# A change to a kernel

A Trainium2 kernel in raw Bass. Each change is traced through the code before it is run; then its result is given, and at the end why.

## The inputs

From the reference program:

~~~python
kernel_name = 'mk_conv_preact_d1_conv_nhwc128_6d1b78'
_drawn_inputs = setup_inputs
def setup_inputs(seed: int = 0):
    np.random.seed(seed)
    _w = jnp.asarray
    def _rec_inputs():
        import jax
        import jax.numpy as jnp
        _gk = jax.random.key(seed)
        x = -0.000125 + 0.9999 * jax.random.normal(jax.random.fold_in(_gk, 1), (16, 64, 256, 128), jnp.float32)
        return x
    x = _rec_inputs()
    def _L0_conv_setup():
        import jax, jax.numpy as jnp
        import numpy as np
        NUM_HEAD = 2
        key = jax.random.key(seed)
        k1, k2, k3 = jax.random.split(key, 3)
        B, G, L, C = (16, 64, 256, 128)
        x = jax.random.normal(k1, (B, G, L, C), dtype=jnp.float32)
        W_qkv = jax.random.normal(k2, (3 * C, C), dtype=jnp.float32) * C ** (-0.5)
        b_qkv = jax.random.normal(k3, (3 * C,), dtype=jnp.float32) * 0.02
        return {'x': x, 'W_qkv': W_qkv, 'b_qkv': b_qkv}
    _L0_conv_all = _L0_conv_setup()
    _L0_conv_in = {k: v for k, v in _L0_conv_all.items() if k in ('W_qkv', 'b_qkv', )}
    del _L0_conv_all
    return {
        "x": x,
        "L0_conv_W_qkv": _L0_conv_in["W_qkv"],
        "L0_conv_b_qkv": _L0_conv_in["b_qkv"],
    }
def setup_inputs(seed=0):
    import zlib
    import numpy as np
    out = dict(_drawn_inputs(seed))
    spreads = {}
    factors = {}
    for name, (base, spread) in spreads.items():
        noise = np.random.default_rng([zlib.crc32(name.encode()), seed]).standard_normal(out[name].shape)
        drawn = base * np.exp(spread * noise) if base else spread * noise
        out[name] = jnp.asarray(drawn.astype(out[name].dtype))
    for name, factor in factors.items():
        out[name] = (out[name] * factor).astype(out[name].dtype)
    return out
~~~

## The kernel

This version passes the check below. Lines that stand in the diff are not repeated here, as marked.

~~~python
import math
from contextlib import ExitStack
import concourse.bass as bass
from concourse import mybir
F32 = mybir.dt.float32
F32R = mybir.dt.float32r
F16 = mybir.dt.float16
I32 = mybir.dt.int32
ALU = mybir.AluOpType
ACT = mybir.ActivationFunctionType
AX = mybir.AxisListType
P = 128
UNROLL = 4
P_SCALE = 2.0 ** 15
V_TOP = 2.0 ** 14
EPS = 1e-5
def groupnorm_attention(nc: bass.Bass, x: bass.AP, w: bass.AP, b: bass.AP, out: bass.AP):
    IMAGES, ROWS, TOK, C = x.shape
    HEADS, GROUPS = 2, 32
    HC = C // HEADS
    GC = C // GROUPS
    J = TOK // P
    BLOCKS = IMAGES * ROWS
    LAST = BLOCKS - 1
    SCALE = 1.0 / math.sqrt(C)
# ... lines 26 to 42 stand in the diff
        def bank(name):
            return ctx.enter_context(nc.psum_tensor(name, [P, 512], F32))
        def sem(name):
# ... lines 46 to 78 stand in the diff
        st = sb("st", [P, 6, GROUPS])
        dev = sb("dev", [P, GROUPS, 2])
        wide = sb("wide", [P, 2, GROUPS, GC])
        norm = sb("norm", [P, 2, 2])
        mean_of = sb("mean_of", [P, P])
        var_of = sb("var_of", [P, P])
# ... lines 85 to 118 stand in the diff
        stat_mm = sem("stat_mm")
        w_loaded = sem("w_loaded")
# ... lines 121 to 150 stand in the diff
                sp.dma_start(b_in[:, t:t + 1], b[t * P:(t + 1) * P].rearrange("(d a) -> d a", a=1)).then_inc(w_loaded, 16)
# ... lines 152 to 300 stand in the diff
                if part == 0:
                    pe.wait_ge(stat_step, n + MEANS_READY)
                    pe.matmul(o_bank[:, STAT_AT:STAT_AT + GROUPS], mean_of[:, :], st[:, 0, :],
                              start=True, stop=True).then_inc(stat_mm, 1)
                elif part == 1:
                    pe.wait_ge(stat_step, n + SQUARES_READY)
                    pe.matmul(o_bank[:, STAT_AT:STAT_AT + GROUPS], var_of[:, :], st[:, 3, :], start=True, stop=True)
                    pe.transpose(o_bank[:, STAT_AT + GROUPS:STAT_AT + GROUPS + P],
                                 wide[:, 0, :, :].rearrange("p g c -> p (g c)"), ident[:, :]).then_inc(stat_mm, 1)
                else:
# ... lines 311 to 433 stand in the diff
                             ).then_inc(bn_done, 1)
            def measure_first(part, group):
                ins = dve.bn_stats(first_bn[:, group, 2 * part:2 * part + 2, :].rearrange("p a b -> p (a b)"),
                                   image[:, 0, part * LB:(part + 1) * LB, :].rearrange(
                                       "p r (j c) -> p (r j) c", j=J)[:, :, group * GC:(group + 1) * GC])
                if part == LOADS - 1:
                    ins.then_inc(bn_done, 1)
            def statistics(n, images, par, k, parts, bn, dev):
                if k > 1:
                    dve.wait_ge(stat_step, n + (k - 1))
                if k == 1:
                    dve.wait_ge(bn_done, (images + 1) * GROUPS)
                    ins = dve.tensor_reduce(st[:, 0, :], bn[:, :, :, 1], AX.X, ALU.add)
                elif k == 2:
                    dve.wait_ge(stat_mm, images * 3 + 1)
                    ins = dve.tensor_scalar(st[:, 1, :], o_bank[:, STAT_AT:STAT_AT + GROUPS], 2.0 / parts, None, ALU.mult)
                elif k == 3:
                    ins = dve.tensor_tensor(dev[:, :, :], bn[:, :, :, 1],
                                            st[:, 1, :].unsqueeze(2).broadcast_to([P, GROUPS, parts]), ALU.subtract)
                elif k == 4:
                    ins = dve.tensor_tensor(dev[:, :, :], dev[:, :, :], dev[:, :, :], ALU.mult)
                elif k == 5:
                    ins = dve.scalar_tensor_tensor(out=dev[:, :, :], in0=dev[:, :, :], scalar=HALF_COUNT * 2.0 / parts,
                                                   in1=bn[:, :, :, 2], op0=ALU.mult, op1=ALU.add)
                elif k == 6:
                    ins = dve.tensor_reduce(st[:, 3, :], dev[:, :, :], AX.X, ALU.add)
                elif k == 7:
                    ins = dve.tensor_scalar(wide[:, 0, :, :], st[:, 1, :].unsqueeze(2).broadcast_to([P, GROUPS, GC]),
                                            -1.0, None, ALU.mult)
                elif k == 8:
                    dve.wait_ge(stat_mm, images * 3 + 2)
                    ins = dve.tensor_scalar(st[:, 4, :], o_bank[:, STAT_AT:STAT_AT + GROUPS], EPS, None, ALU.add)
                elif k == 9:
                    ins = dve.tensor_copy(norm[:, par, 0:1], o_bank[:, STAT_AT + GROUPS:STAT_AT + GROUPS + 1])
                elif k == 10:
                    ins = dve.tensor_scalar(st[:, 2, :].bitcast(I32), st[:, 4, :].bitcast(I32), 1, None,
                                            ALU.logical_shift_right)
                elif k == 11:
                    ins = dve.tensor_scalar(st[:, 5, :].bitcast(I32), st[:, 2, :].bitcast(I32), -1.0,
                                            float(0x5F3759DF), ALU.mult, ALU.add)
                elif k in (12, 15, 18):
                    ins = dve.tensor_tensor(st[:, 2, :], st[:, 5, :], st[:, 5, :], ALU.mult)
                elif k in (13, 16, 19):
                    ins = dve.scalar_tensor_tensor(out=st[:, 2, :], in0=st[:, 2, :], scalar=-0.5,
                                                   in1=st[:, 4, :], op0=ALU.mult, op1=ALU.mult)
                elif k in (14, 17, 20):
                    ins = dve.scalar_tensor_tensor(out=st[:, 5, :], in0=st[:, 2, :], scalar=1.5,
                                                   in1=st[:, 5, :], op0=ALU.add, op1=ALU.mult)
                elif k == 21:
                    ins = dve.tensor_copy(wide[:, 1, :, :], st[:, 5, :].unsqueeze(2).broadcast_to([P, GROUPS, GC]))
# ... lines 484 to 497 stand in the diff
                n[0] += 1
# ... lines 499 to 527 stand in the diff
                    measure_first(part, group)
# ... lines 529 to 587 stand in the diff
            pool.wait_ge(const_done, 3)
            pool.affine_select(out=ident[:, :], in_=ident[:, :], compare_op=ALU.not_equal, fill=1.0, base=0,
                               pattern=[[-1, P]], channel_multiplier=1).then_inc(const_done, 1)
# ... lines 591 to 601 stand in the diff
    import numpy as _np
    import concourse.bacc as _bacc
    from concourse import mybir as _mybir
    from concourse.bass_utils import run_bass_kernel_spmd as _run
    nc = _bacc.Bacc("TRN2", target_bir_lowering=False, num_devices=1)
    arrays, args = {}, []
    for name in _INS:
        a = _np.ascontiguousarray(inputs[name])
        arrays[f"in_{name}_dram"] = a
        args.append(nc.dram_tensor(f"in_{name}_dram", a.shape, _mybir.dt.from_np(a.dtype), kind="ExternalInput").ap())
    shape = inputs["x"].shape
    args.append(nc.dram_tensor("out_0_dram", shape, _mybir.dt.float32, kind="ExternalOutput").ap())
    groupnorm_attention(nc, *args)
    r = _run(nc, [arrays], core_ids=[0])
    return r.results[0]["out_0_dram"]
~~~

## The check

Each version is built for the chip and then run in the instruction-level simulator with its race detector on. The run must end, and the outputs must be finite and agree with the reference within bounds. A version can fail by a data race, a semaphore race, a deadlock, NaN or inf, wrong values, a read of memory that it has not written, or a refusal by the build. The simulator fills memory that was never written with NaN and refuses most reads of bytes that still belong to an earlier tile.

## Change 1, to the kernel above

~~~diff
--- before.py
+++ after.py
@@ -26,17 +26,18 @@
     NORM_COUNT = ROWS * TOK * GC
     HALF_COUNT = ROWS * J * GC // 2
     assert C == P and J == 2 and ROWS * J * GC == 512 and BLOCKS % UNROLL == 0
-    PAIRS = ROWS // 2
     FINISH = 12
     STATS_FROM = ROWS - FINISH - GROUPS
     assert STATS_FROM % UNROLL == 0 and FINISH % UNROLL == 0
     X_AHEAD = 2
-    MEASURE = "measure"
+    MEASURE, LOAD = "measure", "load"
     LOADS = 4
-    assert LOADS * UNROLL <= STATS_FROM
     LB = ROWS // LOADS
+    SETTLE = UNROLL
+    assert SETTLE + LOADS * UNROLL <= STATS_FROM
+    QK, PAIR = HEADS * J * TOK, HEADS * J * J
     x_img = x.rearrange("n r (p j) c -> n p r (j c)", j=J)
-    out_pairs = out.rearrange("n (k r) (p j) c -> (n k) p r (j c)", r=2, j=J)
+    out_rows = out.rearrange("n r (p j) c -> (n r) p (j c)", j=J)
     with ExitStack() as ctx:
         def sb(name, shape, dt=F32):
             return ctx.enter_context(nc.sbuf_tensor(name, shape, dt))
@@ -46,33 +47,31 @@
             return ctx.enter_context(nc.semaphore(name))
         image = sb("image", [P, 2, ROWS, J * C])
         x_ring = sb("x_ring", [P, 4, J * C])
-        xb_ring = sb("xb_ring", [P, 4, J * C])
         y_ring = sb("y_ring", [P, 4, J * C])
-        xc_hi = sb("xc_hi", [P, 2, TOK], F32R)
-        xc_lo = sb("xc_lo", [P, 2, TOK], F32R)
-        qk_hi = sb("qk_hi", [P, 2, 2, TOK], F32R)
-        qk_lo = sb("qk_lo", [P, 2, 2, TOK], F32R)
-        prob = sb("prob", [P, 2, HEADS, J, TOK])
-        p_hi = sb("p_hi", [P, 2, HEADS, J * TOK], F16)
-        p_lo = sb("p_lo", [P, 2, HEADS, J * TOK], F16)
-        v_full = sb("v_full", [P, 2, J, HEADS, HC])
+        xc = sb("xc", [P, 4, TOK])
+        qk = sb("qk", [P, 2, 2, TOK])
+        prob = sb("prob", [P, 2, QK])
+        p_hi = sb("p_hi", [P, 2, QK], F16)
+        p_lo = sb("p_lo", [P, 2, QK], F16)
+        pt_hi = sb("pt_hi", [P, 4, PAIR, P], F16)
+        pt_lo = sb("pt_lo", [P, 4, PAIR, P], F16)
         v_hi = sb("v_hi", [P, 4, J, HEADS, HC + 1], F16)
         v_lo = sb("v_lo", [P, 4, J, HEADS, HC + 1], F16)
         neg_max = sb("neg_max", [P, 2, HEADS, J])
         rsum = sb("rsum", [P, 2, J * HEADS])
         o_norm = sb("o_norm", [P, 2, J * HEADS, HC])
-        o_back = sb("o_back", [P, 2, J * HEADS * HC])
         ident = sb("ident", [P, P])
         w_in = sb("w_in", [P, 3, C])
         b_in = sb("b_in", [P, 3])
         w_t = sb("w_t", [P, 3, C])
-        w_norm = sb("w_norm", [P, 3, C])
-        w_hi = sb("w_hi", [P, 2, 3, C], F32R)
-        w_lo = sb("w_lo", [P, 2, 3, C], F32R)
-        v_bound = sb("v_bound", [P, 4])
+        w_norm = sb("w_norm", [P, 2, 3, C])
+        bound = sb("bound", [P, 3])
+        v_scale = sb("v_scale", [P, 4])
         spread = sb("spread", [P, 2, P])
-        v_back = sb("v_back", [P, J, C])
-        v_bias = sb("v_bias", [P, J, C])
+        vb_row = sb("vb_row", [P, C])
+        vb_hi = sb("vb_hi", [P, C], F16)
+        vb_split = sb("vb_split", [P, C], F16)
+        half_ones = sb("half_ones", [P, P], F16)
         bn = sb("bn", [P, GROUPS, 2, 3])
         first_bn = sb("first_bn", [P, GROUPS, 2 * LOADS, 3])
         first_dev = sb("first_dev", [P, GROUPS, 2 * LOADS])
@@ -85,34 +84,30 @@
         xt_bank = bank("xt_bank")
         qk_bank = bank("qk_bank")
         v_bank = bank("v_bank")
-        s_bank = [bank(f"s_bank{h}") for h in range(HEADS)]
-        t_bank = [bank(f"t_bank{h}") for h in range(HEADS)]
+        s_bank = [[bank(f"s_bank{m}{h}") for h in range(HEADS)] for m in range(2)]
         o_bank = bank("o_bank")
         o_view = o_bank[:, 0:J * HEADS * (HC + 1)].rearrange("p (a c) -> p a c", c=HC + 1)
         first_in = [sem(f"first_in{i}") for i in range(LOADS)]
         loaded = [sem(f"loaded{i}") for i in range(2)]
         ring_in = [sem(f"ring_in{i}") for i in range(2)]
         stored = [sem(f"stored{i}") for i in range(2)]
+        hi_in = [sem(f"hi_in{i}") for i in range(2)]
+        lo_in = [sem(f"lo_in{i}") for i in range(2)]
         xt_done = sem("xt_done")
-        xhi_done = sem("xhi_done")
-        xlo_done = sem("xlo_done")
-        xb_done = sem("xb_done")
+        xc_done = sem("xc_done")
         qk_done = sem("qk_done")
-        qkhi_done = sem("qkhi_done")
-        qklo_done = sem("qklo_done")
+        qkc_done = sem("qkc_done")
         v_done = sem("v_done")
         vhi_done = sem("vhi_done")
         vlo_done = sem("vlo_done")
         s_done = sem("s_done")
         max_done = [sem(f"max_done{h}") for h in range(HEADS)]
-        exp_done = [sem(f"exp_done{h}") for h in range(HEADS)]
-        t_done = [sem(f"t_done{h}") for h in range(HEADS)]
-        phi_done = [sem(f"phi_done{h}") for h in range(HEADS)]
-        plo_done = [sem(f"plo_done{h}") for h in range(HEADS)]
+        exp_done = sem("exp_done")
+        phi_done = sem("phi_done")
+        plo_done = sem("plo_done")
         pv_done = sem("pv_done")
         rsum_done = sem("rsum_done")
         o_done = sem("o_done")
-        back_done = sem("back_done")
         y_done = sem("y_done")
         bn_done = sem("bn_done")
         stat_step = sem("stat_step")
@@ -121,30 +116,93 @@
         const_done = sem("const_done")
         setup_dve = sem("setup_dve")
         setup_pe = sem("setup_pe")
-        STAT_STEPS = 25
+        waited = sem("waited")
+        STAT_STEPS = 23
         MEANS_READY, SQUARES_READY, RSTD_READY = 1, 7, 21
         STAT_AT = J * HEADS * (HC + 1)
         STAT_MM_AT = (0, 2, 6)
         STAT_OPS_AT = {0: ((1,),), 1: ((2,), (3,), (4,), (5,)), 2: ((6,), (7,)), 3: ((8, 9), (10,), (11,), (12,)),
                        4: ((13,), (14,), (15,), (16,)), 5: ((17,), (18,), (19,), (20,)), 6: ((21,),),
-                       7: ((22,), (23,), (24,), (25,))}
+                       7: ((22,), (23,))}
         block = ctx.enter_context(nc.Block())
         def known_below(base, n):
             return isinstance(base, int) and base < n
+        def landed(base, v):
+            return base * 8 + 16 * (v // 2 + 1)
+        def wait_apart(eng, what, count):
+            eng.wait_ge(what, count).then_inc(waited, 1)
+        def schedule(eng, order, share=None):
+            def step(base, first_row, u, par, row=None, what=None):
+                def run(lead, stage, *head):
+                    v = u + lead
+                    if isinstance(base, int) and not 0 <= base + v <= LAST:
+                        return
+                    if row is None:
+                        at = (par, first_row + v)
+                    else:
+                        at = (par if 0 <= row + lead < ROWS else 1 - par, (row + lead) % ROWS)
+                    stage(*head, base, v, at)
+                def next_image(place):
+                    if what is not None and (place == MEASURE) == (what[0] == MEASURE):
+                        share(base, u, par, what, place)
+                order(run, next_image)
+            def run_image(img, par, first, last):
+                g = img * ROWS
+                start = SETTLE
+                if first:
+                    start = 2 * UNROLL
+                    for i in range(-2 * UNROLL, start):
+                        step(i // UNROLL * UNROLL, i // UNROLL * UNROLL, i % UNROLL, par, None,
+                             (LOAD, img + 1, 0) if i == UNROLL else None)
+                else:
+                    for i in range(SETTLE):
+                        step(g + i // UNROLL * UNROLL, 0, i % UNROLL, par, i)
+                with eng.Fori(0, (STATS_FROM - start) // UNROLL) as t:
+                    for u in range(UNROLL):
+                        step(t * UNROLL + g + start, t * UNROLL + start, u, par, None,
+                             (LOAD, img + 1, t + (start - SETTLE) // UNROLL) if u == 0 and not last else None)
+                with eng.Fori(0, GROUPS // UNROLL) as t:
+                    for u in range(UNROLL):
+                        step(t * UNROLL + g + STATS_FROM, t * UNROLL + STATS_FROM, u, par, None,
+                             None if last else (MEASURE, img + 1, t * UNROLL + u))
+                for i in range(FINISH):
+                    row = ROWS - FINISH + i
+                    step(g + row // UNROLL * UNROLL, 0, row % UNROLL, par, row,
+                         None if last else ("finish", img + 1, i))
+                if last:
+                    for i in range(2 * UNROLL):
+                        step(g + ROWS + i // UNROLL * UNROLL, 0, i % UNROLL, par, ROWS + i)
+            run_image(0, 0, True, False)
+            with eng.Fori(0, IMAGES // 2 - 1) as q:
+                for s in range(2):
+                    run_image(q * 2 + (1 + s), 1 - s, False, False)
+            run_image(IMAGES - 1, (IMAGES - 1) % 2, False, True)
         @block.sync
         def _(sp):
-            def load_image(img, part, parity):
-                rows = bass.ds(part * LB, LB)
-                sp.dma_start(image[:, parity, rows, :], x_img[img, :, rows, :]).then_inc(loaded[parity], 16)
-            def refill(g0, row0, parity, k):
-                if not known_below(g0, UNROLL):
-                    sp.wait_ge(xt_done, g0 + (2 * k + 2 - 4))
-                    sp.wait_ge(xb_done, g0 + (2 * k + 2 - 4))
-                sp.dma_start(x_ring[:, 2 * k:2 * k + 2, :],
-                             image[:, parity, bass.ds(row0 + 2 * k, 2), :]).then_inc(ring_in[k], 16)
-            def store(g0, pair0, k):
-                sp.wait_ge(y_done, g0 + (2 * k + 2))
-                sp.dma_start(out_pairs[bass.ds(pair0 + k, 1)].rearrange("a p r c -> (a p) r c"),
+            def refill(base, v, at):
+                par, row = at
+                if v % 2:
+                    return
+                k = v % 4 // 2
+                if known_below(base, 2 - v):
+                    sp.wait_ge(first_in[0], 16)
+                if not known_below(base, 4 - v):
+                    sp.wait_ge(xt_done, base + (v - 2))
+                sp.dma_start(x_ring[:, 2 * k:2 * k + 2, :], image[:, par, bass.ds(row, 2), :]).then_inc(ring_in[k], 16)
+            def transpose_high(base, v, at):
+                if not known_below(base, 4 - v):
+                    wait_apart(sp, pv_done, base + (v - 3))
+                wait_apart(sp, phi_done, base + (v + 1))
+                sp.dma_start_transpose(pt_hi[:, v % 4, :, :], p_hi[:, v % 2, :]).then_inc(hi_in[v % 2], 16)
+            def transpose_low(base, v, at):
+                wait_apart(sp, plo_done, base + (v + 1))
+                sp.dma_start_transpose(pt_lo[:, v % 4, :, :], p_lo[:, v % 2, :]).then_inc(lo_in[v % 2], 16)
+            def store(base, v, at):
+                if v % 2:
+                    return
+                k = v % 4 // 2
+                sp.wait_ge(y_done, base + (v + 2))
+                sp.dma_start(out_rows[bass.ds(base + v, 2)].rearrange("r p c -> p r c"),
                              y_ring[:, 2 * k:2 * k + 2, :]).then_inc(stored[k], 16)
             sp.dma_start(w_in[:, :, :], w.rearrange("(t d) c -> d t c", d=P)).then_inc(w_loaded, 16)
             for t in range(3):
@@ -152,149 +210,65 @@
             for part in range(LOADS):
                 sp.dma_start(image[:, 0, part * LB:(part + 1) * LB, :],
                              x_img[0, :, part * LB:(part + 1) * LB, :]).then_inc(first_in[part], 16)
-            def run_image(img, par, is_first, is_last):
-                g = img * ROWS
-                if is_first:
-                    sp.wait_ge(first_in[0], 16)
-                    assert 2 * UNROLL <= LB
-                    refill(0, 0, par, 0)
-                    refill(0, 0, par, 1)
-                def loop(t):
-                    for k in range(2):
-                        refill(t * UNROLL + g + UNROLL, t * UNROLL + UNROLL, par, k)
-                        if not known_below(t, 1) or not is_first:
-                            store(t * UNROLL + g - UNROLL, t * 2 + img * PAIRS - 2, k)
-                loop(0)
-                start = 1
-                if not is_last:
-                    if not is_first:
-                        for k in range(2):
-                            sp.wait_ge(ring_in[k], 4 * g)
-                    load_image(img + 1, 0, 1 - par)
-                    with sp.Fori(start, LOADS) as t:
-                        loop(t)
-                        load_image(img + 1, t, 1 - par)
-                    start = LOADS
-                with sp.Fori(0, ROWS // UNROLL - 1 - start) as t:
-                    loop(t + start)
-                for k in range(2):
-                    if not is_last:
-                        refill(g + ROWS, 0, 1 - par, k)
-                    store(g + (ROWS - 2 * UNROLL), img * PAIRS + (PAIRS - 4), k)
-                if is_last:
-                    for k in range(2):
-                        store(g + (ROWS - UNROLL), img * PAIRS + (PAIRS - 2), k)
-            run_image(0, 0, True, False)
-            with sp.Fori(0, IMAGES // 2 - 1) as q:
-                for s in range(2):
-                    run_image(q * 2 + (1 + s), 1 - s, False, False)
-            run_image(IMAGES - 1, (IMAGES - 1) % 2, False, True)
+            def order(run, next_image):
+                run(-2, transpose_low)
+                run(+5, refill)
+                run(-6, store)
+                run(-1, transpose_high)
+            schedule(sp, order)
             for k in range(2):
                 sp.wait_ge(stored[k], 16 * BLOCKS // 4)
-        def schedule(eng, order, share=None):
-            def step(base, u, par, row=None, what=None):
-                def run(lead, stage, *head):
-                    v = u + lead
-                    if isinstance(base, int) and not 0 <= base + v <= LAST:
-                        return
-                    stage(*head, base, v, par if row is None or 0 <= row + lead < ROWS else 1 - par)
-                def next_image(place):
-                    if what is not None and (place == MEASURE) == (what[0] == MEASURE):
-                        share(base, u, par, what, place)
-                order(run, next_image)
-            def run_image(img, par, first, last):
-                g = img * ROWS
-                start = 0
-                if first:
-                    start = 2 * UNROLL
-                    for i in range(-UNROLL, start):
-                        step(i // UNROLL * UNROLL, i % UNROLL, par)
-                with eng.Fori(0, (STATS_FROM - start) // UNROLL) as t:
-                    for u in range(UNROLL):
-                        step(t * UNROLL + g + start, u, par)
-                with eng.Fori(0, GROUPS // UNROLL) as t:
-                    for u in range(UNROLL):
-                        step(t * UNROLL + g + STATS_FROM, u, par, None,
-                             None if last else (MEASURE, img + 1, t * UNROLL + u))
-                for i in range(FINISH):
-                    row = ROWS - FINISH + i
-                    step(g + row // UNROLL * UNROLL, row % UNROLL, par, row, None if last else ("finish", img + 1, i))
-                if last:
-                    for u in range(UNROLL):
-                        step(g + ROWS, u, par)
-            run_image(0, 0, True, False)
-            with eng.Fori(0, IMAGES // 2 - 1) as q:
-                for s in range(2):
-                    run_image(q * 2 + (1 + s), 1 - s, False, False)
-            run_image(IMAGES - 1, (IMAGES - 1) % 2, False, True)
-        def split(base, v):
-            return base + v // UNROLL * UNROLL, v % UNROLL
         @block.tensor
         def _(pe):
-            def x_transpose(base, v, par):
-                g, m = split(base, v)
-                pe.wait_ge(ring_in[m // 2], 4 * g + 16)
+            def x_transpose(base, v, at):
+                m = v % 4
+                pe.wait_ge(ring_in[m // 2], base * 4 + 16 * (v // 4 + 1))
                 if not known_below(base, 1 - v):
-                    pe.wait_ge(xlo_done, base + v)
+                    pe.wait_ge(xc_done, base + v)
                 for j in range(J):
                     mm = pe.transpose(xt_bank[:, j * P:(j + 1) * P], x_ring[:, m, j * C:(j + 1) * C], ident[:, :])
                 mm.then_inc(xt_done, 1)
-            def project_qk(base, v, par):
-                pe.wait_ge(xlo_done, base + (v + 1))
+            def project_qk(base, v, at):
+                pe.wait_ge(xc_done, base + (v + 1))
                 if not known_below(base, 1 - v):
-                    pe.wait_ge(qklo_done, base + v)
-                m = v % 2
+                    pe.wait_ge(qkc_done, base + v)
                 for t in range(2):
-                    o = qk_bank[:, t * TOK:(t + 1) * TOK]
-                    pe.matmul(o, w_lo[:, par, t, :], xc_hi[:, m, :], start=True, stop=False)
-                    pe.matmul(o, w_hi[:, par, t, :], xc_lo[:, m, :], start=False, stop=False)
-                    mm = pe.matmul(o, w_hi[:, par, t, :], xc_hi[:, m, :], start=False, stop=True)
+                    mm = pe.matmul(qk_bank[:, t * TOK:(t + 1) * TOK], w_norm[:, at[0], t, :], xc[:, v % 4, :],
+                                   start=True, stop=True)
                 mm.then_inc(qk_done, 1)
-            def project_v(base, v, par):
+            def project_v(base, v, at):
                 if not known_below(base, 1 - v):
-                    pe.wait_ge(vhi_done, base + v)
-                m = v % 2
+                    pe.wait_ge(vlo_done, base + v)
+                pe.matmul(v_bank[:, 0:J * C], half_ones[:, :], vb_split[:, :].unsqueeze(1).broadcast_to([P, J, C]),
+                          start=True, stop=False)
                 for j in range(J):
-                    o = v_bank[:, j * C:(j + 1) * C]
-                    c = slice(j * P, (j + 1) * P)
-                    pe.matmul(o, xc_lo[:, m, c], w_hi[:, par, 2, :], start=True, stop=False)
-                    pe.matmul(o, xc_hi[:, m, c], w_lo[:, par, 2, :], start=False, stop=False)
-                    mm = pe.matmul(o, xc_hi[:, m, c], w_hi[:, par, 2, :], start=False, stop=True)
+                    mm = pe.matmul(v_bank[:, j * C:(j + 1) * C], xc[:, v % 4, j * P:(j + 1) * P],
+                                   w_norm[:, at[0], 2, :], start=False, stop=(j == J - 1))
                 mm.then_inc(v_done, 1)
-            def scores(base, v, par):
-                pe.wait_ge(qklo_done, base + (v + 1))
-                if not known_below(base, 1 - v):
-                    for h in range(HEADS):
-                        pe.wait_ge(exp_done[h], base + v)
+            def scores(base, v, at):
+                pe.wait_ge(qkc_done, base + (v + 1))
+                if not known_below(base, 2 - v):
+                    pe.wait_ge(exp_done, base + (v - 1))
                 m = v % 2
                 for a in range(J):
-                    for n, (q, k) in enumerate(((qk_lo, qk_hi), (qk_hi, qk_lo), (qk_hi, qk_hi))):
-                        for h in range(HEADS):
-                            c = slice(h * HC, (h + 1) * HC)
-                            mm = pe.matmul(s_bank[h][:, a * TOK:(a + 1) * TOK], q[c, m, 0, a * P:(a + 1) * P],
-                                           k[c, m, 1, :], start=(n == 0), stop=(n == 2))
+                    for h in range(HEADS):
+                        c = slice(h * HC, (h + 1) * HC)
+                        mm = pe.matmul(s_bank[m][h][:, a * TOK:(a + 1) * TOK], qk[c, m, 0, a * P:(a + 1) * P],
+                                       qk[c, m, 1, :], start=True, stop=True)
                 mm.then_inc(s_done, 1)
-            def p_transpose(h, base, v, par):
-                pe.wait_ge(exp_done[h], base + (v + 1))
-                if not known_below(base, 1 - v):
-                    pe.wait_ge(plo_done[h], base + v)
-                for j in range(J):
-                    for a in range(J):
-                        mm = pe.transpose(t_bank[h][:, j * TOK + a * P:j * TOK + (a + 1) * P],
-                                          prob[:, v % 2, h, a, j * P:(j + 1) * P], ident[:, :])
-                mm.then_inc(t_done[h], 1)
-            def values(base, v, par):
+            def values(base, v, at):
+                pe.wait_ge(hi_in[v % 2], landed(base, v))
+                pe.wait_ge(lo_in[v % 2], landed(base, v))
                 pe.wait_ge(vlo_done, base + (v + 1))
                 if not known_below(base, 1 - v):
                     pe.wait_ge(o_done, base + v)
-                m = v % 2
+                m = v % 4
                 for h in range(HEADS):
-                    pe.wait_ge(plo_done[h], base + (v + 1))
                     for a in range(J):
                         for j in range(J):
-                            c = slice(j * TOK + a * P, j * TOK + (a + 1) * P)
-                            for n, (pp, vv) in enumerate(((p_lo, v_hi), (p_hi, v_lo), (p_hi, v_hi))):
-                                mm = pe.matmul(o_view[:, a * HEADS + h, :], pp[:, m, h, c], vv[:, v % 4, j, h, :],
+                            i = (h * J + a) * J + j
+                            for n, (pp, vv) in enumerate(((pt_lo, v_hi), (pt_hi, v_lo), (pt_hi, v_hi))):
+                                mm = pe.matmul(o_view[:, a * HEADS + h, :], pp[:, m, i, :], vv[:, m, j, h, :],
                                                start=(j == 0 and n == 0), stop=(j == J - 1 and n == 2))
                 mm.then_inc(pv_done, 1)
             def statistics(n, part):
@@ -311,123 +285,112 @@
                     pe.wait_ge(stat_step, n + RSTD_READY)
                     pe.transpose(o_bank[:, STAT_AT:STAT_AT + P],
                                  wide[:, 1, :, :].rearrange("p g c -> p (g c)"), ident[:, :]).then_inc(stat_mm, 1)
-            pe.wait_ge(const_done, 12)
-            pe.wait_ge(setup_dve, 9)
+            pe.wait_ge(const_done, 13)
+            pe.wait_ge(setup_dve, 5)
             for t in range(3):
-                pe.transpose(s_bank[0][:, t * P:(t + 1) * P], w_in[:, t, :], ident[:, :])
+                pe.transpose(s_bank[0][0][:, t * P:(t + 1) * P], w_in[:, t, :], ident[:, :])
             for i in range(2):
-                mm = pe.transpose(s_bank[1][:, i * P:(i + 1) * P], spread[:, i, :], ident[:, :])
+                mm = pe.transpose(s_bank[0][1][:, i * P:(i + 1) * P], spread[:, i, :], ident[:, :])
             mm.then_inc(setup_pe, 1)
             for part in range(3):
                 statistics(0, part)
             pe.wait_ge(stat_step, STAT_STEPS)
-            def share(base, u, par, what, pos):
-                if what[2] in STAT_MM_AT:
-                    pe.wait_ge(o_done, base + (u - 2))
+            def share(base, u, par, what, place):
+                if what[0] == "finish" and what[2] in STAT_MM_AT:
+                    pe.wait_ge(o_done, base + (u - 3))
                     statistics(what[1] * STAT_STEPS, STAT_MM_AT.index(what[2]))
             def order(run, next_image):
+                run(0, scores)
                 run(+1, project_qk)
-                run(-1, p_transpose, 0)
-                run(0, scores)
-                run(-1, p_transpose, 1)
-                run(+1, project_v)
+                run(0, project_v)
                 next_image(0)
-                run(-2, values)
+                run(-3, values)
                 run(+3, x_transpose)
             schedule(pe, order, share)
         @block.scalar
         def _(act):
-            def x_high(base, v, par):
-                m = v % 2
+            def x_copy(base, v, at):
                 act.wait_ge(xt_done, base + (v + 1))
-                if not known_below(base, 2 - v):
-                    act.wait_ge(v_done, base + (v - 1))
-                act.activation(xc_hi[:, m, :], xt_bank[:, 0:TOK], ACT.Identity,
-                               bias=norm[:, par, 0:1]).then_inc(xhi_done, 1)
-            def qk_high(base, v, par):
-                m = v % 2
+                if not known_below(base, 4 - v):
+                    act.wait_ge(v_done, base + (v - 3))
+                act.activation(xc[:, v % 4, :], xt_bank[:, 0:TOK], ACT.Identity,
+                               bias=norm[:, at[0], 0:1]).then_inc(xc_done, 1)
+            def qk_copy(base, v, at):
                 act.wait_ge(qk_done, base + (v + 1))
                 if not known_below(base, 2 - v):
                     act.wait_ge(s_done, base + (v - 1))
                 for t in range(2):
-                    ins = act.activation(qk_hi[:, m, t, :], qk_bank[:, t * TOK:(t + 1) * TOK], ACT.Identity,
+                    ins = act.activation(qk[:, v % 2, t, :], qk_bank[:, t * TOK:(t + 1) * TOK], ACT.Identity,
                                          bias=b_in[:, t:t + 1])
-                ins.then_inc(qkhi_done, 1)
-            def v_high(base, v, par):
+                ins.then_inc(qkc_done, 1)
+            def v_high(base, v, at):
                 act.wait_ge(v_done, base + (v + 1))
                 if not known_below(base, 4 - v):
                     act.wait_ge(pv_done, base + (v - 3))
-                bank_view = v_bank[:, 0:J * C].rearrange("p (j h c) -> p j h c", j=J, h=HEADS)
-                if not known_below(base, 2 - v):
-                    act.wait_ge(vlo_done, base + (v - 1))
-                act.activation(v_full[:, v % 2, :, :, :], bank_view, ACT.Copy)
-                act.activation(v_hi[:, v % 4, :, :, 0:HC], bank_view, ACT.Copy).then_inc(vhi_done, 1)
-            def exponent(h, base, v, par):
+                act.activation(v_hi[:, v % 4, :, :, 0:HC],
+                               v_bank[:, 0:J * C].rearrange("p (j h c) -> p j h c", j=J, h=HEADS),
+                               ACT.Copy).then_inc(vhi_done, 1)
+            def exponent(h, base, v, at):
                 m = v % 2
                 act.wait_ge(max_done[h], base + (v + 1))
-                if not known_below(base, 2 - v):
-                    act.wait_ge(t_done[h], base + (v - 1))
+                if h == 0 and not known_below(base, 2 - v):
+                    act.wait_ge(plo_done, base + (v - 1))
                 for a in range(J):
-                    ins = act.activation(prob[:, m, h, a, :], s_bank[h][:, a * TOK:(a + 1) * TOK], ACT.Exp,
+                    c = (h * J + a) * TOK
+                    ins = act.activation(prob[:, m, c:c + TOK], s_bank[m][h][:, a * TOK:(a + 1) * TOK], ACT.Exp,
                                          bias=neg_max[:, m, h, a:a + 1])
-                ins.then_inc(exp_done[h], 1)
-            def p_high(h, base, v, par):
-                act.wait_ge(t_done[h], base + (v + 1))
-                if not known_below(base, 2 - v):
-                    act.wait_ge(pv_done, base + (v - 1))
-                act.activation(p_hi[:, v % 2, h, :], t_bank[h][:, :], ACT.Copy,
-                               scale=P_SCALE).then_inc(phi_done[h], 1)
-            act.wait_ge(setup_dve, 13)
-            def share(base, u, par, what, pos):
-                if what[2] == FINISH - X_AHEAD:
+                if h == HEADS - 1:
+                    ins.then_inc(exp_done, 1)
+            act.wait_ge(setup_dve, 16)
+            def share(base, u, par, what, place):
+                if what[0] == LOAD:
+                    part = what[2]
+                    if not isinstance(what[1], int) or what[1] > 1:
+                        act.wait_ge(y_done, (what[1] - 1) * ROWS)
+                    rows = bass.ds(part * LB, LB)
+                    act.dma_start(image[:, 1 - par, rows, :], x_img[what[1], :, rows, :]).then_inc(loaded[1 - par], 16)
+                elif what[0] == "finish" and what[2] == FINISH - X_AHEAD:
                     act.wait_ge(stat_step, (what[1] + 1) * STAT_STEPS)
             def order(run, next_image):
                 next_image(0)
-                run(+2, x_high)
-                run(+1, qk_high)
+                run(-1, exponent, 0)
+                run(-1, exponent, 1)
+                run(+2, x_copy)
+                run(+1, qk_copy)
                 run(0, v_high)
-                run(-1, p_high, 0)
-                run(-1, p_high, 1)
-                run(0, exponent, 0)
-                run(0, exponent, 1)
             schedule(act, order, share)
         @block.vector
         def _(dve):
-            def x_low(base, v, par):
-                m = v % 2
-                dve.wait_ge(xhi_done, base + (v + 1))
-                dve.scalar_tensor_tensor(out=xc_lo[:, m, :], in0=xt_bank[:, 0:TOK], scalar=norm[:, par, 0:1],
-                                         in1=xc_hi[:, m, :].bitcast(F32), op0=ALU.add,
-                                         op1=ALU.subtract).then_inc(xlo_done, 1)
-            def qk_low(base, v, par):
-                m = v % 2
-                dve.wait_ge(qkhi_done, base + (v + 1))
-                for t in range(2):
-                    ins = dve.scalar_tensor_tensor(out=qk_lo[:, m, t, :], in0=qk_bank[:, t * TOK:(t + 1) * TOK],
-                                                   scalar=b_in[:, t:t + 1], in1=qk_hi[:, m, t, :].bitcast(F32),
-                                                   op0=ALU.add, op1=ALU.subtract)
-                ins.then_inc(qklo_done, 1)
-            def row_max(h, base, v, par):
+            def row_max(h, base, v, at):
                 m = v % 2
                 dve.wait_ge(s_done, base + (v + 1))
-                dve.tensor_reduce(neg_max[:, m, h, :], s_bank[h][:, :].rearrange("p (a k) -> p a k", a=J),
+                if not known_below(base, 2 - v):
+                    dve.wait_ge(exp_done, base + (v - 1))
+                dve.tensor_reduce(neg_max[:, m, h, :], s_bank[m][h][:, :].rearrange("p (a k) -> p a k", a=J),
                                   AX.X, ALU.max, negate=True).then_inc(max_done[h], 1)
-            def p_low(h, base, v, par):
-                dve.wait_ge(phi_done[h], base + (v + 1))
-                dve.scalar_tensor_tensor(out=p_lo[:, v % 2, h, :], in0=t_bank[h][:, :], scalar=P_SCALE,
-                                         in1=p_hi[:, v % 2, h, :], op0=ALU.mult,
-                                         op1=ALU.subtract).then_inc(plo_done[h], 1)
-            def sums(base, v, par):
+            def p_low(base, v, at):
+                dve.wait_ge(phi_done, base + (v + 1))
+                if not known_below(base, 2 - v):
+                    dve.wait_ge(lo_in[v % 2], landed(base, v - 2))
+                dve.scalar_tensor_tensor(out=p_lo[:, v % 2, :], in0=prob[:, v % 2, :], scalar=P_SCALE,
+                                         in1=p_hi[:, v % 2, :], op0=ALU.mult,
+                                         op1=ALU.subtract).then_inc(plo_done, 1)
+            def v_low(base, v, at):
+                dve.wait_ge(vhi_done, base + (v + 1))
+                dve.tensor_tensor(v_lo[:, v % 4, :, :, 0:HC],
+                                  v_bank[:, 0:J * C].rearrange("p (j h c) -> p j h c", j=J, h=HEADS),
+                                  v_hi[:, v % 4, :, :, 0:HC], ALU.subtract).then_inc(vlo_done, 1)
+            def sums(base, v, at):
                 dve.wait_ge(pv_done, base + (v + 1))
                 dve.reciprocal(rsum[:, v % 2, :], o_view[:, :, HC]).then_inc(rsum_done, 1)
-            def divide(base, v, par):
+            def divide(base, v, at):
                 m = v % 2
                 dve.wait_ge(rsum_done, base + (v + 1))
                 if not known_below(base, 2 - v):
-                    dve.wait_ge(back_done, base + (v - 1))
-                dve.tensor_tensor(o_norm[:, m, :, :], o_view[:, :, 0:HC],
-                                  rsum[:, m, :].unsqueeze(2).broadcast_to([P, J * HEADS, HC]),
-                                  ALU.mult).then_inc(o_done, 1)
+                    dve.wait_ge(y_done, base + (v - 1))
+                dve.scalar_tensor_tensor(out=o_norm[:, m, :, :], in0=o_view[:, :, 0:HC], scalar=v_scale[:, 2:3],
+                                         in1=rsum[:, m, :].unsqueeze(2).broadcast_to([P, J * HEADS, HC]),
+                                         op0=ALU.mult, op1=ALU.mult).then_inc(o_done, 1)
             def measure(group, par):
                 dve.bn_stats(bn[:, bass.ds(group, 1), :, :].rearrange("p g a b -> p (g a b)"),
                              image[:, par, :, :].rearrange("p r (j c) -> p (r j) c", j=J)[:, :, bass.ds(group * GC, GC)]
@@ -484,14 +447,9 @@
                 elif k == 22:
                     dve.wait_ge(stat_mm, images * 3 + 3)
                     ins = dve.tensor_copy(norm[:, par, 1:2], o_bank[:, STAT_AT:STAT_AT + 1])
-                elif k == 23:
-                    ins = dve.tensor_scalar(w_norm[:, :, :], w_t[:, :, :], norm[:, par, 1:2], None, ALU.mult)
-                elif k == 24:
-                    ins = dve.tensor_copy(w_hi[:, par, :, :], w_norm[:, :, :])
                 else:
                     assert k == STAT_STEPS
-                    ins = dve.tensor_tensor(w_lo[:, par, :, :], w_norm[:, :, :], w_hi[:, par, :, :].bitcast(F32),
-                                            ALU.subtract)
+                    ins = dve.tensor_scalar(w_norm[:, par, :, :], w_t[:, :, :], norm[:, par, 1:2], None, ALU.mult)
                 ins.then_inc(stat_step, 1)
             n = [0]
             def chain(ins):
@@ -499,29 +457,29 @@
                 ins.then_inc(setup_dve, 1)
                 dve.wait_ge(setup_dve, n[0])
             dve.wait_ge(w_loaded, 64)
-            dve.tensor_reduce(v_bound[:, 0:1], w_in[:, 2, :], AX.X, ALU.add, apply_absolute_value=True)\
-                .then_inc(setup_dve, 1)
-            n[0] += 1
             chain(dve.tensor_scalar(w_in[:, 0, :], w_in[:, 0, :], SCALE, None, ALU.mult))
-            chain(dve.tensor_scalar(v_bound[:, 1:2], v_bound[:, 0:1], math.sqrt(NORM_COUNT), 2.0 ** -60,
-                                    ALU.mult, ALU.max))
-            chain(dve.tensor_scalar(v_bound[:, 2:3].bitcast(I32), v_bound[:, 1:2].bitcast(I32), 0x7F800000, None,
-                                    ALU.bitwise_and))
-            chain(dve.tensor_scalar(v_bound[:, 2:3], v_bound[:, 2:3], 1.0 / V_TOP, None, ALU.mult))
-            chain(dve.reciprocal(v_bound[:, 3:4], v_bound[:, 2:3]))
-            chain(dve.tensor_scalar(w_in[:, 2, :], w_in[:, 2, :], v_bound[:, 3:4], None, ALU.mult))
+            dve.tensor_reduce(bound[:, 0:1], w_in[:, 2, :], AX.X, ALU.add, apply_absolute_value=True)
+            chain(dve.tensor_reduce(bound[:, 1:2], b_in[:, 2:3], AX.X, ALU.add, apply_absolute_value=True))
+            chain(dve.tensor_scalar(bound[:, 2:3], bound[:, 0:1], math.sqrt(NORM_COUNT), bound[:, 1:2],
+                                    ALU.mult, ALU.add))
             dve.wait_ge(const_done, 4)
-            chain(dve.tensor_scalar(spread[:, 0, :], mean_of[:, :], 0.0, v_bound[:, 2:3], ALU.mult, ALU.add))
+            chain(dve.tensor_scalar(spread[:, 0, :], mean_of[:, :], 0.0, bound[:, 2:3], ALU.mult, ALU.add))
             chain(dve.tensor_scalar(spread[:, 1, :], mean_of[:, :], 0.0, b_in[:, 2:3], ALU.mult, ALU.add))
             dve.wait_ge(setup_pe, 1)
-            chain(dve.tensor_copy(w_t[:, :, :], s_bank[0][:, 0:3 * P].rearrange("p (t c) -> p t c", t=3)))
-            for j in range(J):
-                chain(dve.tensor_copy(v_back[:, j, :], s_bank[1][:, 0:P]))
-            dve.tensor_scalar(b_in[:, 0:1], b_in[:, 0:1], SCALE, None, ALU.mult).then_inc(setup_dve, 1)
-            n[0] += 1
-            for j in range(J):
-                chain(dve.tensor_copy(v_bias[:, j, :], s_bank[1][:, P:2 * P]))
-            assert n[0] == 15
+            chain(dve.tensor_reduce(v_scale[:, 0:1], s_bank[0][1][:, 0:P], AX.X, ALU.max))
+            chain(dve.tensor_scalar(v_scale[:, 0:1], v_scale[:, 0:1], 2.0 ** -60, None, ALU.max))
+            chain(dve.tensor_scalar(v_scale[:, 1:2].bitcast(I32), v_scale[:, 0:1].bitcast(I32), 0x7F800000, None,
+                                    ALU.bitwise_and))
+            chain(dve.tensor_scalar(v_scale[:, 2:3], v_scale[:, 1:2], 1.0 / V_TOP, None, ALU.mult))
+            chain(dve.reciprocal(v_scale[:, 3:4], v_scale[:, 2:3]))
+            chain(dve.tensor_copy(w_t[:, 0:2, :], s_bank[0][0][:, 0:2 * P].rearrange("p (t c) -> p t c", t=2)))
+            chain(dve.tensor_scalar(w_t[:, 2, :], s_bank[0][0][:, 2 * P:3 * P], v_scale[:, 3:4], None, ALU.mult))
+            chain(dve.tensor_scalar(vb_row[:, :], s_bank[0][1][:, P:2 * P], v_scale[:, 3:4], None, ALU.mult))
+            chain(dve.tensor_copy(vb_hi[:, :], vb_row[:, :]))
+            chain(dve.tensor_tensor(vb_split[:, :], vb_row[:, :], vb_hi[:, :], ALU.subtract))
+            chain(dve.tensor_scalar(b_in[:, 0:1], b_in[:, 0:1], SCALE, None, ALU.mult))
+            chain(dve.tensor_copy(vb_split[0:P // 2, :], vb_hi[0:P // 2, :]))
+            assert n[0] == 17
             for part in range(LOADS):
                 dve.wait_ge(first_in[part], 16)
                 for group in range(GROUPS):
@@ -529,59 +487,49 @@
             for k in range(1, STAT_STEPS + 1):
                 statistics(0, 0, 0, k, 2 * LOADS, first_bn, first_dev)
             dve.wait_ge(stat_step, STAT_STEPS)
-            def share(base, u, par, what, pos):
+            def share(base, u, par, what, place):
                 if what[0] == MEASURE:
                     if u == 0:
                         dve.wait_ge(loaded[1 - par], (what[1] - 1 + par) * (8 * LOADS)
                                     + (1 - par) * (16 * LOADS))
                     measure(what[2], 1 - par)
-                else:
+                elif what[0] == "finish":
                     ops = STAT_OPS_AT.get(what[2], ())
-                    if pos < len(ops):
-                        for k in ops[pos]:
+                    if place < len(ops):
+                        for k in ops[place]:
                             statistics(what[1] * STAT_STEPS, what[1], 1 - par, k, 2, bn, dev)
-                    elif pos == 0 and what[2] == FINISH - X_AHEAD:
+                    elif place == 0 and what[2] == FINISH - X_AHEAD:
                         dve.wait_ge(stat_step, (what[1] + 1) * STAT_STEPS)
             def order(run, next_image):
                 next_image(0)
-                run(-2, p_low, 1)
+                run(-4, sums)
+                run(-2, p_low)
                 next_image(1)
-                run(+2, x_low)
-                run(-3, divide)
-                run(+1, qk_low)
+                run(-4, divide)
+                run(-1, v_low)
                 next_image(2)
                 run(0, row_max, 0)
                 run(0, row_max, 1)
                 next_image(3)
-                run(-1, p_low, 0)
                 next_image(MEASURE)
-                run(-2, sums)
             schedule(dve, order, share)
         @block.gpsimd
         def _(pool):
-            def v_low(base, v, par):
-                m = v % 2
-                pool.wait_ge(vhi_done, base + (v + 1))
-                pool.tensor_tensor(v_lo[:, v % 4, :, :, 0:HC], v_full[:, m, :, :, :], v_hi[:, v % 4, :, :, 0:HC],
-                                   ALU.subtract).then_inc(vlo_done, 1)
-            def add_bias(base, v, par):
-                g, m = split(base, v)
-                pool.wait_ge(ring_in[m // 2], 4 * g + 16)
+            def p_high(base, v, at):
+                if not known_below(base, 2 - v):
+                    wait_apart(pool, hi_in[v % 2], landed(base, v - 2))
+                    wait_apart(pool, plo_done, base + (v - 1))
+                wait_apart(pool, exp_done, base + (v + 1))
+                pool.tensor_scalar(p_hi[:, v % 2, :], prob[:, v % 2, :], P_SCALE, 1.0, ALU.mult,
+                                   ALU.mult).then_inc(phi_done, 1)
+            def finish(base, v, at):
+                par, row = at
+                m = v % 4
+                pool.wait_ge(o_done, base + (v + 1))
                 if not known_below(base, 4 - v):
-                    pool.wait_ge(y_done, base + (v - 3))
-                pool.tensor_tensor(xb_ring[:, m, :], x_ring[:, m, :],
-                                   v_bias[:, :, :].rearrange("p j c -> p (j c)"), ALU.add).then_inc(xb_done, 1)
-            def finish(base, v, par):
-                g, m = split(base, v)
-                pool.wait_ge(o_done, base + (v + 1))
-                pool.tensor_tensor(o_back[:, v % 2, :], o_norm[:, v % 2, :, :].rearrange("p a c -> p (a c)"),
-                                   v_back[:, :, :].rearrange("p j c -> p (j c)"), ALU.mult).then_inc(back_done, 1)
-                pool.wait_ge(back_done, base + (v + 1))
-                pool.wait_ge(xb_done, base + (v + 1))
-                if not known_below(base, 4 - v):
-                    pool.wait_ge(stored[m // 2], 4 * g)
-                pool.tensor_tensor(y_ring[:, m, :], xb_ring[:, m, :], o_back[:, v % 2, :],
-                                   ALU.add).then_inc(y_done, 1)
+                    pool.wait_ge(stored[m // 2], base * 4 + 16 * (v // 4))
+                pool.tensor_tensor(y_ring[:, m, :], image[:, par, bass.ds(row, 1), :].rearrange("p a c -> p (a c)"),
+                                   o_norm[:, v % 2, :, :].rearrange("p a c -> p (a c)"), ALU.add).then_inc(y_done, 1)
             pool.memset(ident[:, :], 0.0).then_inc(const_done, 1)
             pool.memset(mean_of[:, :], 1.0 / (2 * P)).then_inc(const_done, 1)
             pool.memset(var_of[:, :], 1.0 / NORM_COUNT).then_inc(const_done, 1)
@@ -591,11 +539,10 @@
             for m in range(4):
                 pool.memset(v_hi[:, m, :, :, HC:HC + 1], 1.0).then_inc(const_done, 1)
                 pool.memset(v_lo[:, m, :, :, HC:HC + 1], 0.0).then_inc(const_done, 1)
-            pool.wait_ge(setup_dve, 15)
+            pool.memset(half_ones[:, :], 2.0 / P).then_inc(const_done, 1)
             def order(run, next_image):
-                run(-2, v_low)
-                run(0, add_bias)
-                run(-3, finish)
+                run(-4, finish)
+                run(-1, p_high)
             schedule(pool, order)
 _INS = ["x", "L0_conv_W_qkv", "L0_conv_b_qkv"]
 def kernel(**inputs):
~~~

### Trace

1. The diff, hunk by hunk.
- Constants: `LOAD`, `SETTLE=4`, `QK=1024`, `PAIR=8`, `out_rows`.
- SBUF: the hi/lo F32R tiles go; fp32 `xc`, `qk`, `w_norm[P,2,3,C]` and F16 `pt_hi`, `pt_lo`, `vb_hi`, `vb_split`, `half_ones` arrive.
- PSUM: `s_bank` becomes 2×2, `t_bank` goes; still eight banks. New semaphores `hi_in`, `lo_in`, `xc_done`, `qkc_done`, `waited`; single `exp_done`, `phi_done`, `plo_done`.
- SP: scheduled `refill`, `store` and DMA transposes of `p_hi`, `p_lo`.
- PE: single fp32 matmuls, V bias seeded by a matmul.
- ACT: image loads, one `exp_done` per block.
- DVE: `v_low`, `p_low` from SBUF, new setup chain, 23 statistics steps.
- Pool: `p_high`; `finish` reads `image` directly.

2. Space. In bytes per partition: `image` 131072, rings 8192, `xc` 4096, `qk` 4096, `prob` 8192, `p_hi`/`p_lo` 8192, `pt_hi`/`pt_lo` 16384, `v_hi`/`v_lo` 4160, `o_norm` 2048, weights 6144, remaining small tiles about 11000. The total is near 204000, below the limit of about 208 KiB by more than 5 KiB.

3. Setup counts. `chain` increments: `w_in` scale 1, `bound[:,1:2]` 2, `bound[:,2:3]` 3, spreads 4 and 5, `v_scale` 6 to 10, `w_t` 11 and 12, `vb_row` 13, `vb_hi` 14, `vb_split` 15, `b_in` 16, half copy 17. This matches `assert n[0] == 17`. PE waits for 5 (spreads), ACT for 16 (scaled `b_in`). `const_done`: 3+1+8+1 = 13, as PE waits. Does the unsignalled reduce into `bound[:,0:1]` go stale? The next DVE op is chained and waited on before step 3 reads it. The Trainium skill (VectorE: DVE Perf Modes) states that a semaphore or one intervening op removes the stale read; both are present. Every setup op precedes the statistics on DVE, and PE waits `stat_step >= 23` before its schedule, so `vb_split` and the `s_bank[0][*]` reads are finished.

4. Step coverage. First image: steps -8 to 7, loop 8 to 19, measure 20 to 51, finish 52 to 63. Middle images: 0 to 3, loop 4 to 19 in four trips. Last image adds 8 steps, covering lead -6. Load parts: first image part 0 at `i == 4`, then `t + 1` = 1, 2, 3; middle images `t` = 0 to 3. Four loads each, 64 per image. DVE's wait for image 1 (par 0): 0+64; image 2 (par 1): 2·32 = 64 on `loaded[0]`; image 3: 64+64 = 128. All totals are exact.

5. Counting semaphores. `landed(base, v)` for block b: `hi_in[b%2]` reaches 16·(b//2+1); `base*8` = 16·base/2 agrees, and v = -1 gives base·8, right for b = base-1. `ring_in[k]` for block b: 16·(b//4+1) = `base*4 + 16*(v//4+1)`. `stored`: 16·(b//4), the store of b-4's pair. Can two DMAs share one semaphore in flight? `transpose_high(b)` needs `phi_done >= b+1`, and `p_high(b)` waited `hi_in` for b-2. `transpose_low(b)` likewise goes through `p_low`'s `lo_in` wait. `refill(b)` needs `xt_done >= b-2`, after PE waited on the earlier refill. Each slot carries one transfer at a time.

6. Deadlock at step s. SP: `transpose_low(s-2)` needs DVE step s; `refill(s+5)` needs `x_transpose(s+2)`, PE step s-1; `store(s-6)` needs `finish(s-5)`; `transpose_high(s-1)` needs `values(s-5)` and Pool step s. DVE step s: `sums(s-4)` needs PE step s-1; `p_low(s-2)` needs Pool step s-1 and SP step s-2; `row_max(s)` needs `scores(s)`. PE step s: `scores(s)` needs ACT step s-1; `project_v(s)` needs `v_low(s-1)`, DVE step s, which needs only ACT step s-1; `values(s-3)` needs SP steps s-1 and s-2 and `divide(s-4)`. ACT step s: exponent(s-1) needs `plo_done` of s-3. Pool step s: `divide(s-4)`, then exponent(s-1). ACT's load wait `y_done >= g` at step g+4 needs `finish(g-1)`, Pool step g+3. No cycle appears.

7. Buffer reuse.
- `image[1-par]` overwrite: `finish(g-1)` by the `y_done` wait; refills and `bn_stats` of that image precede it through `ring_in` and DVE's later `o_done`.
- `image` read in `finish` for image 0, rows 16 and up: DVE waited all `first_in` before `divide`. SP refills of row 16 wait `xt_done`, after PE's `stat_step` wait. Refill of the next image's row 0 follows `xt_done` after PE's statistics matmuls, which follow DVE's `loaded` wait.
- `xc[v%4]`: `v_done >= b-3`, with `project_qk(b-4)` earlier on PE, where matmuls complete in order.
- `prob[m]`: `plo_done` of b-2 implies `p_high(b-2)` finished.
- `pt_lo[b%4]`: `transpose_high(b)`, issued earlier on SP, waited `pv_done >= b-3`.
- `v_lo[b%4]`: through `vhi_done`, whose producer waited `pv_done >= b-3`.
- `rsum[m]`: `values(b)` waits `o_done >= b`, later than `divide(b-2)`.
- `w_norm[1-par]`, `norm[1-par]`: last used 60 blocks earlier.

8. PSUM banks. `v_bank`: ACT reads, then DVE after `vhi_done`, then PE after `vlo_done >= b`. `s_bank[m][h]`: DVE's reduce, ACT after `max_done[h]`, PE after `exp_done >= b-1`. The two heads are different row tiles in different banks. `o_bank`: PE statistics at step s follow `o_done >= s-3`, `divide(s-4)`. Can DVE's statistics reads meet `values(s-3)`? Finish step 0: matmul, then `values(s-3)`; DVE's k=2 comes at step s+1, place 0, waiting on PE only through `stat_mm`. PE issues `values(s-3)` right after that matmul; k=2 at DVE step s+1 comes after `row_max(s)` but before `sums(s-3)`, which holds the `pv_done` wait.

9. Following that. DVE's order is `next_image(0)`, then `run(-4, sums)`. `STAT_OPS_AT[1]` place 0 is k=2: `dve.wait_ge(stat_mm, images*3+1)`, then a read of `o_bank[:, 260:292]`. With s = 52: PE does the statistics matmul, then `values(49)` into `o_bank[:, 0:260]`. DVE's earlier waits by step 53: `pv_done >= 49` (`values(48)`), `s_done >= 53` (`scores(52)`, first in PE step 52), `vhi_done >= 52` (`project_v(51)`, PE step 51). None covers `values(49)`. In the other direction `values(49)` waits `o_done >= 49` and `vlo_done >= 50`, both from DVE ops before k=2. So the read is unordered against those writes. The old order ended each DVE step with `run(-2, sums)`, which waited on that same step's `values`; moving `sums` to the next step behind place 0 removed this cover. k=8, 9 at step 55 against `values(51)`, and k=22 at step 59 against `values(55)`, repeat the pattern. The Trainium skill (PSUM — Partial Sum Buffer) states that two engines on one bank and quadrant collide even at disjoint columns, and both accesses span all 128 partitions.

10. Remaining places. `project_v`: the `start=True` seed sets bits on columns 0 to 255 and the later matmuls add; 64·(2/128)·hi + the same for lo gives the bias. V scale is uniform and undone by `v_scale[:,2:3]`; `P_SCALE` cancels through the ones column. The transposes are F16, all from SP. How `dma_start_transpose` maps a [128,1024] source onto [128,8,128] is not printed, and the Trainium skill does not say.

11. Weighing. No build refusal, deadlock or semaphore fault follows from the printed lines. The unordered pair on `o_bank` exists on every schedule, first at finish step 1 of image 0, block 53. The forecast is a PSUM bank conflict reported as a data race; the transpose layout is the lesser risk.

Verdict before the run: it fails with a data race (chance of passing: 14 in 100).

### Result

The version failed with a data race.

~~~text
PsumBankConflict: PSUM bank conflict (core 0): DVE READ(o_bank) and the earlier PE WRITE(o_bank) both use PSUM bank 7, partitions 0-31, and nothing orders them: the earlier instruction is PE instruction #1799 and engine DVE is only synchronized with PE instructions through #1775.
Prior Instruction I-2215 :  PE Matmult out=[dt.float32@o_bank_set+195:[[512, 128], [1, 65]]] in=[dt.float16@v_hi_set+455:[[1040, 128], [1, 65]], dt.float16@pt_hi_set+1920:[[4096, 128], [1, 128]]] start_tensor_calc=False stop_tensor_calc=True tile_size=(128, 128) tile_position=(0, 0)  update:S[pv_done]++1
Current Instruction I-9348 : DVE TensorScalarPtr wait:S[stat_mm]>=4 out=[dt.float32@st_set+32:[[192, 128], [1, 32]]] in=[dt.float32@o_bank_set+260:[[512, 128], [1, 32]], 1] op0=AluOpType.mult reverse0=False op1=AluOpType.bypass reverse1=False apply_transpose=False is_tensor_scalar_addr=False is_scalar_tensor_tensor=False is_tensor_tensor_scan=False negate_second_output=False  update:S[stat_step]++1
~~~

## Trying a fix

Step 9 found this fault: the TensorScalarPtr waiting for stat_mm >= 4 is k == 2 at block 53, and the Matmult ending in pv_done belongs to values(49). With sums ahead of next_image(0), pv_done covers k == 2, 8, 9 and 22.

~~~diff
--- before.py
+++ after.py
@@ -502,6 +502,6 @@
                         dve.wait_ge(stat_step, (what[1] + 1) * STAT_STEPS)
             def order(run, next_image):
+                run(-4, sums)
                 next_image(0)
-                run(-4, sums)
                 run(-2, p_low)
                 next_image(1)
~~~

At DVE step s, sums(s-4) waits for values(s-4), issued in PE step s-1 after the statistics matmul, so place 0 reads a quiet bank. The following values(s-3) waits for divide(s-4), later on DVE. The wait only moves ahead of place 0 and needs the previous PE step, so no cycle or count changes. The DMA transpose layout and numerics, never reached to the end, remain the main risk. Chance of passing: 79 in 100.

The patched version passed the check.

The passing run bears out the missing `pv_done` cover and shows that no fault lay hidden behind it; the transpose layout and the values held too, in the simulator, since the patched version was not run on a chip. The move cures the fault and keeps the whole change. It gives up a little freedom: `k` of 1, 6, 13, 17 and 21, which read no PSUM, now also follow `sums`. A `pv_done` wait placed in `k` of 2, 8 and 22 alone would also have given the order.

## Why change 1 failed

The deciding rule is in the Trainium skill (PSUM — Partial Sum Buffer): two engines on one bank and quadrant need an order between them, even at disjoint columns. In the original kernel each DVE step ended with `run(-2, sums)`, which waited for the `values` behind that step's statistics matmul, before the next step's place 0 read the bank.

By that page a chip is harmed when the accesses overlap in time: status 1004 and wrong read data.

The trace in hindsight. Step 9 decided it, by the right cause. Its repeats at steps 55 and 59 are closed by the same move in the patched version.

One count is false. Step 7's "last used 60 blocks earlier" fits `w_norm` (read at step g-1, written at g+59), but `norm[:, par, 0:1]` is read at g-3 and written at g+55, 58 steps apart. That line also closed on distance and named no wait.

Step 10 left the `dma_start_transpose` layout open. The patched version keeps those lines and passes, which settles the doubt for the simulator only.

To carry over. When stages are reordered on an engine that reads a PSUM bank shared by two uses, list each read of that bank and find the wait before it that covers the latest earlier PE write to any column of the bank in the quadrants it reads, and the wait that keeps the next PE write there behind the read. A wait inside a moved neighbouring stage may have been that cover.
